# Group normalization, then shifted separable three-tap smoothing added to the input

A Trainium2 kernel in raw Bass, and a series of changes to it. Each change is traced through the code, then its result is given.

The input is cut into 96 tiles of 128 partitions by 4096 pixels: 48 positions in two halves, taken in units of three tiles that share two normalization groups. The sync engine streams tiles through nine slots of `xs`, the tensor engine sums a unit and spreads its statistics through `sum_ps`, `mean_ps` and `var_ps`, and the scalar engine forms means and squares and copies each centred tile into the zero-bordered `frame`. The gpsimd engine turns the variance into the vertical weights `col_w`. The vector engine first builds the offset tables, then smooths each frame horizontally into `smooth` and adds three vertically weighted copies to the tile in its slot. Semaphores that count tiles, units or steps order the engines, and `tile_done` lets the sync engine store a tile, after which `stored` lets it reuse the slot.

## The inputs

The reference program's inputs, by name, type and shape:

~~~text
x: float32 [16, 768, 64, 64]
L0_conv_offset: float32 [48, 2]
~~~

## The kernel

This version passes the check below.

~~~python
import concourse.bass as bass
from concourse import mybir
from contextlib import ExitStack
def build(nc, x, offset, out):
    f32 = mybir.dt.float32
    i32 = mybir.dt.int32
    bf16 = mybir.dt.bfloat16
    ALU = mybir.AluOpType
    ACT = mybir.ActivationFunctionType
    P = 128
    POSITIONS, HALVES, BIND, IMAGES, H, W = x.shape
    assert BIND * IMAGES == P
    PIX = H * W
    CHANNELS = POSITIONS * BIND
    GROUPS = 32
    GROUP_CH = CHANNELS // GROUPS
    GROUP_N = GROUP_CH * PIX
    UT = 3
    HALF = P // 2
    BLOCKS = POSITIONS // UT
    UNITS = BLOCKS * HALVES
    TILES = UNITS * UT
    SLOTS = 9
    SCALE = 64.0
    EPS = 1e-5
    BANK = 512
    CHUNKS = PIX // BANK
    SIDES = [H, 50, 34, 18]
    LEAST = [0] + [H + 1 - s for s in SIDES[1:]]
    MOST = [a - 1 for a in LEAST[1:]] + [H]
    PAD = max(m + s - H for m, s in zip(MOST, SIDES))
    LEFT = PAD + 1
    PITCH = W + LEFT
    FRAME_ROWS = PAD + H + PAD + 2
    PAIRS = [(5, 0), (10, 15), (7, 2), (8, 13), (3, 1), (12, 14), (6, 4), (9, 11)]
    ORDER = [(block, half) for pair in PAIRS for half in range(HALVES) for block in pair]
    x_tiles = x.rearrange("j t c b h w -> j t (c b) (h w)")
    out_tiles = out.rearrange("j t c b h w -> j t (c b) (h w)")
    def of_tile(tiles, n):
        block, half = ORDER[n // UT]
        return tiles[block * UT + n % UT, half]
    WORDS = 4
    KIND, TO, FROM, COLUMN = range(WORDS)
    EDGE_BITS = (PITCH - 1).bit_length()
    ROW_BITS = (H - SIDES[-1]).bit_length()
    ctx = ExitStack()
    with ctx:
        def sb(name, shape, dt=f32):
            return ctx.enter_context(nc.sbuf_tensor(name, shape, dt))
        def pb(name, shape, dt=f32):
            return ctx.enter_context(nc.psum_tensor(name, shape, dt))
        def sem(name):
            return ctx.enter_context(nc.semaphore(name))
        xs = sb("xs", [P, SLOTS * PIX + 2 * TILES])
        frame = sb("frame", [P, FRAME_ROWS * PITCH])
        smooth = sb("smooth", [P, PIX])
        unused = sb("unused", [P, PIX], bf16)
        bands = sb("bands", [P, 2 * BIND, IMAGES])
        halves = sb("halves", [P, 2, BIND, IMAGES])
        small = sb("small", [P, 53])
        zeros = small[:, 0:1]
        eps = small[:, 1:2]
        power = small[:, 2:5]
        mean_sum = small[:, 5:6]
        neg_mean = small[:, 6:9]
        fill_mean = small[:, 9:12]
        squares = small[:, 12:15]
        var = small[:, 15:18]
        rstd0, fix, rstd = (small[:, 18 + i * UT:18 + (i + 1) * UT] for i in range(3))
        col_flat = small[:, 27:45]
        own_mean = small[:, 45:48]
        own_sum = small[:, 48:49]
        mean_64 = small[:, 49:51]
        spread = small[:, 51:53]
        col_w = col_flat.rearrange("p (u k) -> p u k", k=3)
        side_w = xs[:, SLOTS * PIX:SLOTS * PIX + 2 * TILES].rearrange("p (n k) -> p n k", k=2)
        base_w = sb("base_w", [P, TILES, 3])
        words = sb("words", [P, WORDS * (TILES + 1)], i32)
        fills = sb("fills", [P, TILES], i32)
        setup = smooth[:, 0:10 * 2 * POSITIONS].rearrange("p (n f a) -> p n f a", n=10, a=2)
        off = setup[:, 0]
        whole = setup[:, 1]
        rest = setup[:, 2]
        tmp = setup[:, 3]
        norm = setup[:, 4]
        kind = setup[:, 5]
        shrink = setup[:, 6]
        e = setup[:, 7:10]
        TURNS = TILES // SLOTS + 1
        slot_of = smooth[:, 26 * TILES:26 * TILES + TURNS * SLOTS]
        word_of = words[:, 0:WORDS * TILES].rearrange("p (n k) -> p n k", k=WORDS)
        given = smooth[:, 21 * TILES:21 * TILES + 2 * POSITIONS].rearrange("p (f a) -> p f a", a=2)
        residues = smooth[:, 22 * TILES:22 * TILES + P].rearrange("p (b c) -> p b c", c=BIND)
        residue = smooth[:, 22 * TILES + P:22 * TILES + P + IMAGES]
        MID = BIND // 2
        sum_ps = pb("sum_ps", [P, BANK])
        mean_ps = pb("mean_ps", [P, BANK])
        var_ps = pb("var_ps", [P, UT, BANK])
        frame_v = frame[:, :].rearrange("p (r c) -> p r c", c=PITCH)
        loaded = [sem(f"loaded{s}") for s in range(SLOTS)]
        stored = [sem(f"stored{s}") for s in range(SLOTS)]
        offset_loaded = sem("offset_loaded")
        pool_step = sem("pool_step")
        pool_ready = sem("pool_ready")
        constants_ready = sem("constants_ready")
        slots_ready = sem("slots_ready")
        border_zero = sem("border_zero")
        fills_ready = sem("fills_ready")
        scalar_own_ready = sem("scalar_own_ready")
        vector_sum_ready = sem("vector_sum_ready")
        vector_own_ready = sem("vector_own_ready")
        own_ps_ready = sem("own_ps_ready")
        mean_64_ready = sem("mean_64_ready")
        spread_ready = sem("spread_ready")
        selectors_ready = sem("selectors_ready")
        exp_args_ready = sem("exp_args_ready")
        exps_ready = sem("exps_ready")
        setup_step = sem("setup_step")
        table_ready = sem("table_ready")
        sums_ready = sem("sums_ready")
        mean_sum_ready = sem("mean_sum_ready")
        mean_ps_ready = sem("mean_ps_ready")
        neg_mean_ready = sem("neg_mean_ready")
        fill_mean_ready = sem("fill_mean_ready")
        squares_ready = sem("squares_ready")
        var_ps_ready = sem("var_ps_ready")
        var_ready = sem("var_ready")
        rstd_step = sem("rstd_step")
        col_w_ready = sem("col_w_ready")
        frame_copied = sem("frame_copied")
        frame_ready = sem("frame_ready")
        half_smooth = sem("half_smooth")
        smooth_ready = sem("smooth_ready")
        centre_added = sem("centre_added")
        above_added = sem("above_added")
        tile_done = sem("tile_done")
        block = ctx.enter_context(nc.Block())
        def slot_px(n, a=0, b=PIX):
            s = n % SLOTS
            return xs[:, s * PIX + a:s * PIX + b]
        def choose(engine, value, low, high, emit, scale=1):
            if high - low == 1:
                emit(low)
                return
            middle = (low + high) // 2
            with engine.If(value < middle * scale):
                choose(engine, value, low, middle, emit, scale)
            with engine.Else():
                choose(engine, value, middle, high, emit, scale)
        @block.sync
        def _(sp):
            sp.dma_start(given[:, :, :], offset.partition_broadcast(P)).then_inc(offset_loaded, 16)
            def load(n):
                if n >= SLOTS:
                    sp.wait_ge(stored[n % SLOTS], 16 * (n // SLOTS))
                sp.dma_start(slot_px(n), of_tile(x_tiles, n)).then_inc(loaded[n % SLOTS], 16)
            def store(n):
                sp.wait_ge(tile_done, n + 2)
                sp.dma_start(of_tile(out_tiles, n), slot_px(n)).then_inc(stored[n % SLOTS], 16)
            for n in range(SLOTS):
                load(n)
            for n in range(TILES):
                store(n)
                if 1 <= n <= TILES - SLOTS:
                    load(n - 1 + SLOTS)
            for s in range(SLOTS):
                sp.wait_ge(stored[s], 16 * len(range(s, TILES, SLOTS)))
        @block.gpsimd
        def _(pool):
            V = nc.gpsimd
            V.memset(zeros, 0.0)
            V.memset(eps, EPS).then_inc(constants_ready, 1)
            V.memset(residues[:, :, :], 0.0).then_inc(pool_step, 1)
            V.memset(bands[:, :, :], 0.0)
            V.memset(halves[:, :, :, :], 0.0)
            pool.wait_ge(pool_step, 1)
            V.affine_select(out=residues[:, :, :], in_=residues[:, :, :], compare_op=ALU.not_equal, fill=1.0, base=0,
                            pattern=[[-1, IMAGES], [-IMAGES, BIND]], channel_multiplier=1).then_inc(pool_ready, 1)
            V.memset(power, -0.5)
            for s in range(SLOTS):
                V.memset(slot_of.rearrange("p (n s) -> p n s", s=SLOTS)[:, :, s], float(s * PIX))
            for i in range(2 * UT):
                V.memset(word_of[:, :, COLUMN].rearrange("p (u i) -> p u i", i=2 * UT)[:, :, i], 3 * i)
            V.memset(words[:, WORDS * TILES:], 0).then_inc(slots_ready, 1)
            pool.wait_ge(table_ready, 1)
            STEPS = 1 + 2 * UT
            def weights(u):
                now = u % 2
                pool.wait_ge(var_ready, u + 1)
                V.tensor_tensor(rstd0, var, power, ALU.pow).then_inc(rstd_step, 1)
                pool.wait_ge(rstd_step, STEPS * u + 1)
                for i in range(UT):
                    column = slice(i, i + 1)
                    V.tensor_scalar(fix[:, column], var[:, column], rstd0[:, column], rstd0[:, column],
                                    ALU.mult, ALU.mult).then_inc(rstd_step, 1)
                    pool.wait_ge(rstd_step, STEPS * u + 2 * i + 2)
                    V.tensor_scalar(rstd[:, column], fix[:, column], -0.5, 1.5,
                                    ALU.mult, ALU.add).then_inc(rstd_step, 1)
                    pool.wait_ge(rstd_step, STEPS * u + 2 * i + 3)
                    if u >= 2 and i == 0:
                        pool.wait_ge(tile_done, UT * (u - 1) + 1)
                    V.tensor_scalar(col_w[:, now * UT + i, :], base_w[:, u * UT + i, :], rstd0[:, column],
                                    rstd[:, column], ALU.mult, ALU.mult).then_inc(col_w_ready, 1)
            for u in range(UNITS):
                weights(u)
        @block.tensor
        def _(pe):
            pe.wait_ge(selectors_ready, 1)
            by_band = bands[:, :, :].rearrange("p c b -> p (c b)")
            by_half = halves[:, :, :, :].rearrange("p h c b -> p (h c b)")
            SECOND, ALL, FIRST = by_band[:, 0:P], by_band[:, HALF:HALF + P], by_band[:, P:2 * P]
            OF_FIRST, SAME, OF_SECOND = by_half[:, 0:P], by_half[:, HALF:HALF + P], by_half[:, P:2 * P]
            def sums(u, tiles):
                if u >= 2 and 0 in tiles:
                    pe.wait_ge(mean_sum_ready, u - 1)
                for i in tiles:
                    n = u * UT + i
                    pe.wait_ge(loaded[n % SLOTS], 16 * (n // SLOTS + 1))
                    for c in range(CHUNKS):
                        last = nc.tensor.matmul(sum_ps[:, :], (FIRST, SAME, SECOND)[i],
                                                slot_px(n, c * BANK, (c + 1) * BANK),
                                                start=(i == 0 and c == 0), stop=(i == UT - 1 and c == CHUNKS - 1))
                    if i == UT - 1:
                        last.then_inc(sums_ready, 1)
            def means(u):
                pe.wait_ge(mean_sum_ready, u)
                if u >= 2:
                    pe.wait_ge(neg_mean_ready, u)
                nc.tensor.matmul(mean_ps[:, 0:1], OF_FIRST, mean_sum, start=True, stop=True)
                nc.tensor.matmul(mean_ps[:, 1:2], SAME, mean_sum, start=True, stop=True)
                nc.tensor.matmul(mean_ps[:, 2:3], OF_SECOND, mean_sum, start=True, stop=True).then_inc(mean_ps_ready, 1)
            def first_means():
                first, middle, last = (own_mean[:, i:i + 1] for i in range(UT))
                pe.wait_ge(scalar_own_ready, 1)
                nc.tensor.matmul(var_ps[:, 0, 0:1], ALL, first, start=True, stop=False)
                nc.tensor.matmul(var_ps[:, 1, 0:1], FIRST, first, start=True, stop=False)
                pe.wait_ge(scalar_own_ready, 2)
                nc.tensor.matmul(var_ps[:, 0, 0:1], OF_FIRST, middle, start=False, stop=True)
                nc.tensor.matmul(var_ps[:, 1, 0:1], SAME, middle, start=False, stop=False)
                nc.tensor.matmul(var_ps[:, 2, 0:1], OF_SECOND, middle, start=True, stop=False)
                pe.wait_ge(vector_own_ready, 1)
                nc.tensor.matmul(var_ps[:, 1, 0:1], SECOND, last, start=False, stop=True)
                nc.tensor.matmul(var_ps[:, 2, 0:1], ALL, last, start=False, stop=True).then_inc(own_ps_ready, 1)
            def first_variances():
                pe.wait_ge(neg_mean_ready, 1)
                pe.wait_ge(spread_ready, 2)
                pe.wait_ge(squares_ready, 2)
                first, middle, last = (squares[:, i:i + 1] for i in range(UT))
                first_spread, middle_spread = (spread[:, i:i + 1] for i in range(2))
                nc.tensor.matmul(var_ps[:, 0, 0:1], ALL, first, start=True, stop=False)
                nc.tensor.matmul(var_ps[:, 0, 0:1], ALL, first_spread, start=False, stop=False)
                nc.tensor.matmul(var_ps[:, 0, 0:1], OF_FIRST, middle, start=False, stop=False)
                nc.tensor.matmul(var_ps[:, 0, 0:1], OF_FIRST, middle_spread, start=False, stop=True)
                nc.tensor.matmul(var_ps[:, 1, 0:1], FIRST, first, start=True, stop=False)
                nc.tensor.matmul(var_ps[:, 1, 0:1], FIRST, first_spread, start=False, stop=False)
                nc.tensor.matmul(var_ps[:, 1, 0:1], SAME, middle, start=False, stop=False)
                nc.tensor.matmul(var_ps[:, 1, 0:1], SAME, middle_spread, start=False, stop=False)
                nc.tensor.matmul(var_ps[:, 2, 0:1], OF_SECOND, middle, start=True, stop=False)
                nc.tensor.matmul(var_ps[:, 2, 0:1], OF_SECOND, middle_spread, start=False, stop=False)
                pe.wait_ge(squares_ready, UT)
                nc.tensor.matmul(var_ps[:, 1, 0:1], SECOND, last, start=False, stop=True)
                nc.tensor.matmul(var_ps[:, 2, 0:1], ALL, last, start=False, stop=True).then_inc(var_ps_ready, 1)
            def variances(u):
                first, middle, last = (squares[:, i:i + 1] for i in range(UT))
                pe.wait_ge(var_ready, u)
                pe.wait_ge(squares_ready, UT * u + 1)
                nc.tensor.matmul(var_ps[:, 0, 0:1], ALL, first, start=True, stop=False)
                nc.tensor.matmul(var_ps[:, 1, 0:1], FIRST, first, start=True, stop=False)
                pe.wait_ge(squares_ready, UT * u + 2)
                nc.tensor.matmul(var_ps[:, 0, 0:1], OF_FIRST, middle, start=False, stop=True)
                nc.tensor.matmul(var_ps[:, 1, 0:1], SAME, middle, start=False, stop=False)
                nc.tensor.matmul(var_ps[:, 2, 0:1], OF_SECOND, middle, start=True, stop=False)
                pe.wait_ge(squares_ready, UT * u + 3)
                nc.tensor.matmul(var_ps[:, 1, 0:1], SECOND, last, start=False, stop=True)
                nc.tensor.matmul(var_ps[:, 2, 0:1], ALL, last, start=False, stop=True).then_inc(var_ps_ready, 1)
            first_means()
            for u in range(UNITS):
                if u + 1 < UNITS:
                    sums(u + 1, range(UT - 1))
                if u:
                    variances(u)
                else:
                    first_variances()
                if u + 1 < UNITS:
                    sums(u + 1, range(UT - 1, UT))
                    means(u + 1)
        @block.scalar
        def _(act):
            act.wait_ge(constants_ready, 1)
            left = frame_v[:, PAD:PAD + H, 0:LEFT]
            above = frame[:, 0:PAD * PITCH]
            below = frame[:, (PAD + H) * PITCH:]
            for border in (left, above, below):
                nc.scalar.activation(border, zeros.unsqueeze(1).to_broadcast(border.shape) if border is left
                                     else zeros.to_broadcast(border.shape), ACT.Copy).then_inc(border_zero, 1)
            entry = act.alloc_register("entry")
            slot = act.alloc_register("slot")
            column = act.alloc_register("column")
            def load_fill(n):
                act.reg_load(entry, fills[0:1, bass.ds(n, 1)])
            def fill_frame(u, i, last=False):
                word = act.snap(entry, min_val=0, max_val=(len(SIDES) << EDGE_BITS + ROW_BITS) - 1)
                act.reg_mov(column, word & (1 << EDGE_BITS) - 1)
                edge = act.snap(column, min_val=LEFT - 1, max_val=PITCH - 1)
                row = (word >> EDGE_BITS) & (1 << ROW_BITS) - 1
                rows_kind = act.snap(word >> EDGE_BITS + ROW_BITS)
                base = act.snap(slot, min_val=0, max_val=(SLOTS - 1) * PIX)
                source = act.snap(base + row * W)
                target = act.snap(row * PITCH + PAD * PITCH)
                first = isinstance(u, int) and u == 0 and i == 0
                done = None if first else act.snap(u * UT + i)
                def emit(k):
                    rows = SIDES[k]
                    a = source.with_bounds(min_val=0, max_val=(SLOTS - 1) * PIX + (H - rows) * W)
                    b = target.with_bounds(min_val=PAD * PITCH, max_val=(PAD + H - rows) * PITCH)
                    if not first:
                        act.wait_ge(smooth_ready, done)
                    nc.scalar.activation(
                        frame[:, bass.ds(b, rows * PITCH)].rearrange("p (r c) -> p r c", c=PITCH)[:, :, LEFT:LEFT + W],
                        xs[:, bass.ds(a, rows * W)].rearrange("p (r c) -> p r c", c=W),
                        ACT.Identity, bias=fill_mean[:, i:i + 1]).then_inc(frame_copied, 1)
                choose(act, rows_kind, 0, len(SIDES), emit)
                if not last:
                    load_fill(u * UT + i + 1)
                    act.reg_mov(slot, (base + PIX) % (SLOTS * PIX))
                act.wait_ge(frame_copied, act.snap(u * UT + i + 1))
                nc.scalar.activation(frame_v[:, PAD:PAD + H, bass.ds(edge, 1)],
                                     zeros.unsqueeze(1).to_broadcast([P, H, 1]),
                                     ACT.Copy).then_inc(frame_ready, 1)
            def own_means(i):
                act.wait_ge(loaded[i], 16)
                if i:
                    act.wait_ge(squares_ready, i)
                nc.scalar.activation(unused[:, :], slot_px(i), ACT.Copy, scale=-1.0 / PIX,
                                     accum_out=own_mean[:, i:i + 1]).then_inc(scalar_own_ready, 1)
            def square_own(i):
                act.wait_ge(scalar_own_ready, i + 1)
                nc.scalar.activation(unused[:, :], slot_px(i), ACT.Square, bias=own_mean[:, i:i + 1],
                                     accum_out=squares[:, i:i + 1]).then_inc(squares_ready, 1)
            def first_means():
                act.wait_ge(own_ps_ready, 1)
                nc.scalar.activation(neg_mean, var_ps[:, :, 0], ACT.Copy,
                                     scale=1.0 / GROUP_CH).then_inc(neg_mean_ready, 1)
                nc.scalar.activation(fill_mean, var_ps[:, :, 0], ACT.Copy,
                                     scale=1.0 / GROUP_CH).then_inc(fill_mean_ready, 1)
                nc.scalar.activation(mean_64, var_ps[:, 0:2, 0], ACT.Copy,
                                     scale=64.0 / GROUP_CH).then_inc(mean_64_ready, 1)
                act.wait_ge(neg_mean_ready, 1)
                act.wait_ge(fill_mean_ready, 1)
                act.wait_ge(mean_64_ready, 1)
            def first_spread(i):
                nc.scalar.activation(spread[:, i:i + 1], own_mean[:, i:i + 1], ACT.Square, scale=-64.0,
                                     bias=mean_64[:, i:i + 1]).then_inc(spread_ready, 1)
            def sum_means(u):
                act.wait_ge(sums_ready, u)
                nc.scalar.activation(sum_ps[:, :], sum_ps[:, :], ACT.Copy, scale=-1.0 / (GROUP_N * IMAGES),
                                     accum_out=mean_sum).then_inc(mean_sum_ready, 1)
            def means(u):
                act.wait_ge(mean_ps_ready, u)
                nc.scalar.activation(neg_mean, mean_ps[:, 0:UT], ACT.Copy).then_inc(neg_mean_ready, 1)
                act.wait_ge(neg_mean_ready, u + 1)
            def means_to_fill(u):
                nc.scalar.activation(fill_mean, neg_mean, ACT.Copy).then_inc(fill_mean_ready, 1)
                act.wait_ge(fill_mean_ready, u + 1)
            def square(u, i):
                n = u * UT + i
                act.wait_ge(squares_ready, n)
                nc.scalar.activation(unused[:, :], xs[:, bass.ds(n % SLOTS * PIX, PIX)], ACT.Square,
                                     bias=neg_mean[:, i:i + 1],
                                     accum_out=squares[:, i:i + 1]).then_inc(squares_ready, 1)
            def variances(u, first=False):
                act.wait_ge(var_ps_ready, u + 1)
                if not first:
                    act.wait_ge(col_w_ready, UT * u)
                nc.scalar.activation(var, var_ps[:, :, 0], ACT.Identity, bias=eps,
                                     scale=1.0 / GROUP_N).then_inc(var_ready, 1)
            def unit_of(u, large, ahead=True, first=False):
                fill_frame(u, 0)
                if first:
                    square(u, UT - 1)
                variances(u, first)
                if large:
                    fill_frame(u, 1)
                    sum_means(u + 1)
                    means(u + 1)
                    square(u + 1, 0)
                    square(u + 1, 1)
                elif ahead:
                    sum_means(u + 1)
                    means(u + 1)
                    square(u + 1, 0)
                    fill_frame(u, 1)
                    square(u + 1, 1)
                else:
                    fill_frame(u, 1)
                fill_frame(u, 2, last=not ahead)
                if ahead:
                    means_to_fill(u + 1)
                    square(u + 1, 2)
            own_means(0)
            act.wait_ge(exp_args_ready, 1)
            nc.scalar.activation(e[:, :, :, :], e[:, :, :, :], ACT.Exp, scale=-2.0).then_inc(exps_ready, 1)
            square_own(0)
            own_means(1)
            square_own(1)
            act.reg_mov(slot, 0)
            act.wait_ge(fills_ready, 1)
            load_fill(0)
            first_means()
            for i in range(2):
                first_spread(i)
            act.wait_ge(border_zero, 3)
            unit_of(0, large=True, first=True)
            act.addr_align(256, max_nops=0)
            with act.Fori(0, UNITS // 2 - 1) as pair:
                unit_of(act.snap(2 * pair + 1), large=False)
                unit_of(act.snap(2 * pair + 2), large=True)
            unit_of(UNITS - 1, large=False, ahead=False)
        @block.vector
        def _(dve):
            steps = [0]
            def chained(ins):
                steps[0] += 1
                ins.then_inc(setup_step, 1)
                dve.wait_ge(setup_step, steps[0])
            V = nc.vector
            dve.wait_ge(pool_ready, 1)
            chained(V.tensor_reduce(residue, residues[:, :, :], mybir.AxisListType.X, ALU.add))
            V.tensor_copy(bands[:, MID:MID + BIND, :], residue.unsqueeze(1).to_broadcast([P, BIND, IMAGES]))
            V.tensor_copy(halves[0:HALF, 0], residue[0:HALF].unsqueeze(1).to_broadcast([HALF, BIND, IMAGES]))
            chained(V.tensor_copy(halves[HALF:P, 1], residue[HALF:P].unsqueeze(1).to_broadcast([HALF, BIND, IMAGES])))
            V.engine_nop().then_inc(selectors_ready, 1)
            dve.wait_ge(offset_loaded, 16)
            for b, at in enumerate(block for pair in PAIRS for block in pair):
                last = V.tensor_copy(off[:, b * UT:(b + 1) * UT, :], given[:, at * UT:(at + 1) * UT, :])
            chained(last)
            def by_tile(table):
                return table.rearrange("p (j h t) -> p j h t", h=HALVES, t=2 * UT)
            def for_halves(column):
                return column.rearrange("p (j t) -> p j t", t=2 * UT).unsqueeze(2).to_broadcast(
                    [P, len(PAIRS), HALVES, 2 * UT])
            FAR, ROUNDER = 1024.0, 1.5 * 2.0 ** 23
            chained(V.tensor_scalar(off[:, :, :], off[:, :, :], SCALE, FAR, ALU.mult, ALU.min))
            chained(V.tensor_scalar(off[:, :, :], off[:, :, :], -FAR, None, ALU.max))
            chained(V.tensor_scalar(whole[:, :, :], off[:, :, :], ROUNDER, None, ALU.add))
            chained(V.tensor_scalar(whole[:, :, :], whole[:, :, :], ROUNDER, None, ALU.subtract))
            chained(V.tensor_tensor(rest[:, :, :], off[:, :, :], whole[:, :, :], ALU.subtract))
            for k in range(3):
                chained(V.tensor_scalar(tmp[:, :, :], rest[:, :, :], float(k - 1), None, ALU.add))
                last = V.tensor_tensor(e[:, k], tmp[:, :, :], tmp[:, :, :], ALU.mult)
                if k < 2:
                    chained(last)
            last.then_inc(exp_args_ready, 1)
            chained(V.tensor_scalar(whole[:, :, :], whole[:, :, :], float(H), -float(H), ALU.min, ALU.max))
            size_d, below = tmp, norm
            chained(V.scalar_tensor_tensor(size_d[:, :, :], whole[:, :, :], -1.0, whole[:, :, :],
                                           ALU.mult, ALU.max))
            for n, least in enumerate(LEAST[1:]):
                step = float(SIDES[n] - SIDES[n + 1])
                to = kind if n == 0 else below
                chained(V.tensor_scalar(to[:, :, :], size_d[:, :, :], float(least), None, ALU.is_ge))
                if n == 0:
                    chained(V.tensor_scalar(shrink[:, :, :], to[:, :, :], step, None, ALU.mult))
                else:
                    chained(V.tensor_tensor(kind[:, :, :], kind[:, :, :], to[:, :, :], ALU.add))
                    chained(V.scalar_tensor_tensor(shrink[:, :, :], to[:, :, :], step, shrink[:, :, :],
                                                   ALU.mult, ALU.add))
            positive, window, edge, start, first_row = below, size_d, off, rest, shrink
            chained(V.tensor_scalar(positive[:, :, :], whole[:, :, :], 0.0, None, ALU.is_gt))
            chained(V.tensor_tensor(start[:, :, :], shrink[:, :, :], positive[:, :, :], ALU.mult))
            chained(V.tensor_tensor(window[:, :, :], start[:, :, :], whole[:, :, :], ALU.subtract))
            chained(V.scalar_tensor_tensor(edge[:, :, :], positive[:, :, :], float(W + 1), whole[:, :, :],
                                           ALU.mult, ALU.subtract))
            chained(V.tensor_tensor(first_row[:, :, :], shrink[:, :, :], start[:, :, :], ALU.subtract))
            chained(V.tensor_scalar(edge[:, :, 0], edge[:, :, 0], float(LEFT - 1), None, ALU.add))
            chained(V.scalar_tensor_tensor(edge[:, :, 0], first_row[:, :, 1], float(1 << EDGE_BITS), edge[:, :, 0],
                                           ALU.mult, ALU.add))
            chained(V.scalar_tensor_tensor(edge[:, :, 0], kind[:, :, 1], float(1 << EDGE_BITS + ROW_BITS),
                                           edge[:, :, 0], ALU.mult, ALU.add))
            chained(V.tensor_copy(by_tile(fills[:, :]), for_halves(edge[:, :, 0])))
            V.engine_nop().then_inc(fills_ready, 1)
            chained(V.scalar_tensor_tensor(edge[:, :, 0], kind[:, :, 1], float(len(SIDES)), kind[:, :, 0],
                                           ALU.mult, ALU.add))
            chained(V.tensor_scalar(by_tile(word_of[:, :, KIND]), for_halves(edge[:, :, 0]), -1.0,
                                    float(len(SIDES) ** 2 - 1), ALU.mult, ALU.add))
            chained(V.scalar_tensor_tensor(edge[:, :, 1], start[:, :, 1], float(W), start[:, :, 0],
                                           ALU.mult, ALU.add))
            chained(V.scalar_tensor_tensor(edge[:, :, 0], window[:, :, 1], float(PITCH), window[:, :, 0],
                                           ALU.mult, ALU.add))
            chained(V.tensor_scalar(by_tile(word_of[:, :, FROM]), for_halves(edge[:, :, 0]),
                                    float(PAD * PITCH + LEFT), None, ALU.add))
            dve.wait_ge(slots_ready, 1)
            chained(V.tensor_tensor(by_tile(word_of[:, :, TO]), for_halves(edge[:, :, 1]),
                                    by_tile(slot_of[:, 0:TILES]), ALU.add))
            dve.wait_ge(loaded[UT - 1], 16)
            V.tensor_reduce(own_sum, slot_px(UT - 1), mybir.AxisListType.X, ALU.add).then_inc(vector_sum_ready, 1)
            dve.wait_ge(vector_sum_ready, 1)
            V.tensor_scalar(own_mean[:, UT - 1:UT], own_sum, -1.0 / PIX, None, ALU.mult).then_inc(vector_own_ready, 1)
            dve.wait_ge(exps_ready, 1)
            chained(V.tensor_tensor(norm[:, :, :], e[:, 0], e[:, 1], ALU.add))
            chained(V.tensor_tensor(norm[:, :, :], norm[:, :, :], e[:, 2], ALU.add))
            chained(V.reciprocal(norm[:, :, :], norm[:, :, :]))
            chained(V.reciprocal(tmp[:, :, 0], e[:, 1, :, 0]))
            for k in range(2):
                chained(V.tensor_tensor(by_tile(side_w[:, :, k]), for_halves(e[:, 2 * k, :, 0]),
                                        for_halves(tmp[:, :, 0]), ALU.mult))
            chained(V.tensor_tensor(tmp[:, :, 0], e[:, 1, :, 0], norm[:, :, 0], ALU.mult))
            chained(V.tensor_tensor(tmp[:, :, 0], tmp[:, :, 0], norm[:, :, 1], ALU.mult))
            for k in range(3):
                last = V.tensor_tensor(by_tile(base_w[:, :, k]), for_halves(e[:, k, :, 1]),
                                       for_halves(tmp[:, :, 0]), ALU.mult)
            steps[0] += 1
            last.then_inc(setup_step, 1)
            dve.wait_ge(setup_step, steps[0])
            V.engine_nop().then_inc(table_ready, 1)
            V.engine_nop().then_inc(tile_done, 1)
            next_tile = [dve.alloc_register(name) for name in ("next_kind", "next_to", "next_from", "next_column")]
            done_count = dve.alloc_register("done_count")
            def smooth_tile(rows, cols, src, dst, n, done, weights):
                around = frame[:, bass.ds(src - 1, rows * PITCH + 2)]
                under = xs[:, bass.ds(dst, rows * W)]
                def frame_window(shift):
                    v = around[:, 1 + shift:1 + shift + rows * PITCH]
                    return v.rearrange("p (r c) -> p r c", c=PITCH)[:, :, 0:cols]
                def x_window(a, b):
                    return under.rearrange("p (r c) -> p r c", c=W)[:, a:b, 0:cols]
                sm = smooth[:, 0:rows * cols].rearrange("p (r c) -> p r c", c=cols)
                dve.wait_ge(frame_ready, done)
                V.scalar_tensor_tensor(sm, frame_window(-1), side_w[:, bass.ds(n, 1), 0], frame_window(0),
                                       ALU.mult, ALU.add
                                       ).wait_op(tile_done, done_count, "sem-ge").then_inc(half_smooth, 1)
                dve.reg_load(next_tile, words[0:1, bass.ds(done * WORDS, WORDS)])
                V.scalar_tensor_tensor(sm, frame_window(1), side_w[:, bass.ds(n, 1), 1], sm,
                                       ALU.mult, ALU.add
                                       ).wait_op(half_smooth, done_count, "sem-ge").then_inc(smooth_ready, 1)
                dve.wait_ge(col_w_ready, done)
                V.scalar_tensor_tensor(x_window(0, rows), sm, col_flat[:, bass.ds(weights + 1, 1)], x_window(0, rows),
                                       ALU.mult, ALU.add
                                       ).wait_op(smooth_ready, done_count, "sem-ge").then_inc(centre_added, 1)
                V.scalar_tensor_tensor(x_window(1, rows), sm[:, 0:rows - 1], col_flat[:, bass.ds(weights, 1)],
                                       x_window(1, rows), ALU.mult, ALU.add
                                       ).wait_op(centre_added, done_count, "sem-ge").then_inc(above_added, 1)
                V.scalar_tensor_tensor(x_window(0, rows - 1), sm[:, 1:rows], col_flat[:, bass.ds(weights + 2, 1)],
                                       x_window(0, rows - 1), ALU.mult, ALU.add
                                       ).wait_op(above_added, done_count, "sem-ge").then_inc(tile_done, 1)
            def tile_of(n):
                dve.reg_mov(done_count, n + 1)
                done = dve.snap(done_count, min_val=1, max_val=TILES)
                kind_of = dve.snap(next_tile[KIND], min_val=0, max_val=len(SIDES) ** 2 - 1)
                dst = dve.snap(next_tile[TO], min_val=0, max_val=SLOTS * PIX)
                src = dve.snap(next_tile[FROM], min_val=1, max_val=FRAME_ROWS * PITCH)
                weights = dve.snap(next_tile[COLUMN], min_val=0, max_val=(2 * UT - 1) * 3)
                def emit(code):
                    ky, kx = divmod(len(SIDES) ** 2 - 1 - code, len(SIDES))
                    rows, cols = SIDES[ky], SIDES[kx]
                    most = (PAD + MOST[ky]) * PITCH + LEFT + MOST[kx]
                    smooth_tile(rows, cols, src.with_bounds(min_val=1, max_val=most),
                                dst.with_bounds(min_val=0, max_val=(SLOTS - 1) * PIX + (H - rows) * W + W - cols),
                                n, done, weights)
                choose(dve, kind_of, 0, len(SIDES) ** 2, emit)
            dve.reg_load(next_tile, words[0:1, 0:WORDS])
            dve.addr_align(256, max_nops=0)
            with dve.Fori(0, TILES) as n:
                tile_of(n)
def kernel(x, L0_conv_offset):
    import numpy as np
    import concourse.bacc as bacc
    from concourse.bass_utils import run_bass_kernel_spmd
    BATCH, CHANNELS, H, W = x.shape
    POSITIONS = L0_conv_offset.shape[0]
    BIND = CHANNELS // POSITIONS
    IMAGES = 128 // BIND
    HALVES = BATCH // IMAGES
    laid = np.asarray(x).reshape(HALVES, IMAGES, POSITIONS, BIND, H, W).transpose(2, 0, 3, 1, 4, 5)
    nc = bacc.Bacc("TRN2", target_bir_lowering=False, num_devices=1)
    arrays = {"x_dram": np.ascontiguousarray(laid), "offset_dram": np.ascontiguousarray(L0_conv_offset)}
    aps = [nc.dram_tensor(name, a.shape, mybir.dt.from_np(a.dtype), kind="ExternalInput").ap()
           for name, a in arrays.items()]
    out = nc.dram_tensor("out_dram", laid.shape, mybir.dt.float32, kind="ExternalOutput").ap()
    build(nc, *aps, out)
    r = run_bass_kernel_spmd(nc, [arrays], core_ids=[0])
    back = r.results[0]["out_dram"].reshape(laid.shape).transpose(1, 3, 0, 2, 4, 5)
    return np.ascontiguousarray(back).reshape(BATCH, CHANNELS, H, W)
~~~

## The check

Each version is built for the chip and then run in the instruction-level simulator with its race detector on. The run must end, and the outputs must be finite and agree with the reference within bounds. A version can fail by a data race (a PSUM bank conflict among them), a semaphore race, a deadlock, NaN or inf, wrong values, a read of memory that it has not written, or a refusal by the build. The simulator fills memory that was never written with NaN and refuses most reads of bytes that still belong to an earlier tile.

## Change 1, to the kernel above

~~~diff
--- before.py
+++ after.py
@@ -475,9 +475,9 @@
             chained(V.tensor_scalar(edge[:, :, 0], edge[:, :, 0], float(LEFT - 1), None, ALU.add))
             chained(V.scalar_tensor_tensor(edge[:, :, 0], first_row[:, :, 1], float(1 << EDGE_BITS), edge[:, :, 0],
                                            ALU.mult, ALU.add))
-            chained(V.scalar_tensor_tensor(edge[:, :, 0], kind[:, :, 1], float(1 << EDGE_BITS + ROW_BITS),
-                                           edge[:, :, 0], ALU.mult, ALU.add))
-            chained(V.tensor_copy(by_tile(fills[:, :]), for_halves(edge[:, :, 0])))
+            chained(V.scalar_tensor_tensor(by_tile(fills[:, :]), for_halves(kind[:, :, 1]),
+                                           float(1 << EDGE_BITS + ROW_BITS), for_halves(edge[:, :, 0]),
+                                           ALU.mult, ALU.add))
             V.engine_nop().then_inc(fills_ready, 1)
             chained(V.scalar_tensor_tensor(edge[:, :, 0], kind[:, :, 1], float(len(SIDES)), kind[:, :, 0],
                                            ALU.mult, ALU.add))
~~~

The change computes the fill words in one scalar_tensor_tensor that writes fills directly, where a scalar_tensor_tensor into edge[:, :, 0] was followed by a tensor_copy. Two things are to be checked: whether scalar_tensor_tensor accepts the access patterns that by_tile and for_halves give it, and whether no later instruction needs the combined word that edge[:, :, 0] used to hold.

`for_halves` turns `kind[:, :, 1]` into [8, 2, 6] elements per partition. Positions are 2 elements apart in `setup`, pairs are 12 apart, and the broadcast half dimension has step 0. A step of 0 merges with neither neighbour, so this input has three free dimensions, and so has `for_halves(edge[:, :, 0])`. Elsewhere the kernel gives such patterns to `tensor_copy`, `tensor_scalar` and `tensor_tensor`; its `scalar_tensor_tensor` operands have at most two free dimensions. The Trainium skill's page on DVE scalar operands states that the layout with three 3-D patterns has no immediate. Here two tensor inputs stand beside the immediate `float(1 << EDGE_BITS + ROW_BITS)`, so that layout is closed to it. That points to a limit of two free dimensions for an input of `scalar_tensor_tensor`, the most that the kernel gives it elsewhere.

After the changed lines, the next `scalar_tensor_tensor` writes `edge[:, :, 0]` from `kind[:, :, 1]` and `kind[:, :, 0]` without reading the old word. Later reads of that column see the new content, so nothing needs the combined word there. That place holds, but the build must refuse the instruction at its input pattern.

Verdict: the build refuses it.

Result: the version was refused by the build.

~~~text
AssertionError: scalar_tensor_tensor: in0 lowers to [[4096, 128], [12, 8], [0, 2], [2, 6]], which has 3 free dimensions of more than one element; the compiler back end takes at most two besides the partition dimension (contiguous dimensions merge: slice or rearrange the operand so that they do, or issue one scalar_tensor_tensor per outer index) (the compiler back end: "ScalarTensorTensor instruction requires 2D or 3D inputs")
  line 580, in kernel: build(nc, *aps, out)
  line 419, in build: @block.vector
  line 478, in _: chained(V.scalar_tensor_tensor(by_tile(fills[:, :]), for_halves(kind[:, :, 1]),
~~~

## Change 2, to the kernel above

~~~diff
--- before.py
+++ after.py
@@ -110,6 +110,7 @@
         vector_sum_ready = sem("vector_sum_ready")
         vector_own_ready = sem("vector_own_ready")
         own_ps_ready = sem("own_ps_ready")
+        last_sum_ready = sem("last_sum_ready")
         mean_64_ready = sem("mean_64_ready")
         spread_ready = sem("spread_ready")
         selectors_ready = sem("selectors_ready")
@@ -159,10 +160,19 @@
                 sp.dma_start(of_tile(out_tiles, n), slot_px(n)).then_inc(stored[n % SLOTS], 16)
             for n in range(SLOTS):
                 load(n)
+            EARLY = [(), (0, 1), (), (2,), (3,), (4, 5)]
+            AGAIN = [(-1,), (0,), (1,), (), (2, 3), (4,)]
+            next_load = SLOTS
             for n in range(TILES):
                 store(n)
-                if 1 <= n <= TILES - SLOTS:
-                    load(n - 1 + SLOTS)
+                for i in (EARLY if n < len(EARLY) else AGAIN)[n % len(EARLY)]:
+                    m = n - n % len(EARLY) + i + SLOTS
+                    if next_load <= m < TILES:
+                        for k in range(next_load, m + 1):
+                            load(k)
+                        next_load = m + 1
+            for k in range(next_load, TILES):
+                load(k)
             for s in range(SLOTS):
                 sp.wait_ge(stored[s], 16 * len(range(s, TILES, SLOTS)))
         @block.gpsimd
~~~

The change has the sync engine issue its later loads by the tables EARLY and AGAIN, with next_load as a counter, and allocates the semaphore last_sum_ready. Two things are to be checked: whether every load(k) follows store(k - SLOTS) in the sync engine's order, and whether each store(n) is reached with every tile already loaded that the engines need to raise tile_done to n + 2.

With m = n - n % 6 + i + 9, loads 9 and 10 follow `store(1)`, 11 follows `store(3)`, 12 follows `store(4)`, and 13 and 14 follow `store(5)`. At n = 6 the entry -1 gives 14, which `next_load` = 15 rejects. For each later B = 6, 12, and so on, B + 9 follows store B + 1, B + 10 follows B + 2, B + 11 and B + 12 follow B + 4, B + 13 follows B + 5, and B + 14 follows B + 6. Every `load(k)` stands behind `store(k - 9)`, so the 16 * (k // 9) it awaits comes from stores already issued. Tile 95 is loaded after `store(88)`, and the closing loop is empty.

The tensor engine issues `variances(u)` after `sums(u + 1, range(UT - 1))`, so tile 3u needs loads through 3u + 4. Up to unit 30, `fill_frame(u, 2)`, and `fill_frame(u, 1)` in odd units, follow `sum_means(u + 1)` and need 3u + 5. No tile n needs more than n + 4. Before `store(n)` the issued loads reach n + 6 or further, or tile 95.

Nothing waits on `last_sum_ready`, which brings the semaphores that the code allocates to 54 of the 256 on the core, of which some are reserved.

Verdict: it passes the check.

Result: the version passed the check.

## Change 3, to the kernel above

~~~diff
--- before.py
+++ after.py
@@ -273,14 +273,12 @@
                 pe.wait_ge(squares_ready, UT * u + 3)
                 nc.tensor.matmul(var_ps[:, 1, 0:1], SECOND, last, start=False, stop=True)
                 nc.tensor.matmul(var_ps[:, 2, 0:1], ALL, last, start=False, stop=True).then_inc(var_ps_ready, 1)
-            first_means()
+            sums(0, range(UT))
+            means(0)
             for u in range(UNITS):
                 if u + 1 < UNITS:
                     sums(u + 1, range(UT - 1))
-                if u:
-                    variances(u)
-                else:
-                    first_variances()
+                variances(u)
                 if u + 1 < UNITS:
                     sums(u + 1, range(UT - 1, UT))
                     means(u + 1)
~~~

The change has the tensor engine treat the first unit with sums(0, range(UT)), means(0) and variances(0) in place of first_means and first_variances. Two things are to be checked: whether mean_sum has been written when means(0) reads it, and whether own_ps_ready, on which the scalar engine's first_means waits, still receives its increment.

`mean_sum` is `small[:, 5:6]`. Its only writer is the activation in the scalar engine's `sum_means(u)`, which `unit_of` calls as `sum_means(u + 1)`, so the first call is `sum_means(1)`. The gpsimd memsets of `small` cover `zeros`, `eps` and `power`, columns 0 to 4. On the tensor engine `sums(0, range(UT))` needs only `selectors_ready` and the loads of tiles 0 to 2. Then `means(0)` executes `pe.wait_ge(mean_sum_ready, 0)`, which a count of 0 already meets, and its first matmul takes `mean_sum` as moving operand. That column has never been written, so the matmul reads uninitialised memory.

`own_ps_ready` was raised only by the tensor engine's `first_means`, which is no longer called. The scalar engine stops at `act.wait_ge(own_ps_ready, 1)`, so `square(0, UT - 1)` is never reached and `squares_ready` stays at 2, while `variances(0)` waits for 3. This deadlock is a second fault. The tensor engine passes through `means(0)` before it reaches `variances(0)`, so the unwritten read is met first.

Verdict: it reads memory that it has not written, or goes out of bounds.

Result: the version read memory that it had not written, or went out of bounds.

~~~text
RuntimeError: Attempt to read data for sbuf tensor small (id: 12) accessed memory that's uninitialized
~~~
